# Warm-up matmuls on the tensor engine between the routing phase and the expert phase, with a wide bf16 view as their moving operand

A Trainium2 kernel in raw Bass, reviewed for correctness before it was run.

## The reference

~~~python
import numpy as np
import jax
import jax.numpy as jnp
def _softmax(x, axis=-1):
    return jax.nn.softmax(x, axis=axis)
def _gelu(x):
    return jax.nn.gelu(x, approximate=True)
def _silu(x):
    return jax.nn.silu(x)
def _sigmoid(x):
    return jax.nn.sigmoid(x)
def _layernorm(x, axis=-1, eps=1e-05):
    m = jnp.mean(x, axis=axis, keepdims=True)
    v = jnp.var(x, axis=axis, keepdims=True)
    return (x - m) / jnp.sqrt(v + eps)
def _scatter_add(tgt, idx, src, axis=0):
    return tgt.at[idx].add(src)
def _segment_sum(src, seg, n):
    return jax.ops.segment_sum(src, seg, n)
kernel_name = 'mk_flamingo_gated_d1_seqx_r8_79acd5'
def setup_inputs(seed: int=0):
    np.random.seed(seed)
    _w = jnp.asarray
    def _rec_inputs():
        import jax
        import jax.numpy as jnp
        _rk = jax.random.key(seed)
        x = -0.0002928 + 1 * jax.random.normal(jax.random.fold_in(_rk, 1), (2, 512, 128), jnp.float32)
        _lenS = 512 - jax.random.randint(jax.random.fold_in(_rk, 7), (2,), 0, max(1, 512 // 4) + 1, jnp.int32)
        _lenS2 = 154 - jax.random.randint(jax.random.fold_in(_rk, 8), (2,), 0, max(1, 154 // 4) + 1, jnp.int32)
        _ctx_1024P = jax.random.normal(jax.random.fold_in(_rk, 11), (2, 16, 128), jnp.float32)
        _ctx_1024c = jax.random.dirichlet(jax.random.fold_in(_rk, 511), 0.3 * jnp.ones((16,), jnp.float32), (2, 154))
        _ctx_1024t = jnp.einsum('bsk,bkd->bsd', _ctx_1024c, _ctx_1024P)
        _ctx_1024t = _ctx_1024t * jax.lax.rsqrt(jnp.mean(jnp.square(_ctx_1024t)) + 1e-12) * 0.953939
        ctx_1024 = -1.39393e-06 + 0.999914 * (_ctx_1024t + 0.3 * jax.random.normal(jax.random.fold_in(_rk, 611), (2, 154, 128), jnp.float32))
        _g = jax.random.normal(jax.random.fold_in(_rk, 9001), (2, 1), jnp.float32)
        _g = jnp.sign(_g) * jnp.maximum(jnp.abs(_g), 1.0) + (_g == 0) * 1.0
        g_xattn = _g[0]
        g_ffn = _g[1]
        return (x, ctx_1024, g_xattn, g_ffn)
    x, ctx_1024, g_xattn, g_ffn = _rec_inputs()
    def _L0_xattn_setup():
        import jax, jax.numpy as jnp
        import numpy as np
        EMBED_DIM = 128
        NUM_HEADS = 16
        HEAD_DIM = EMBED_DIM // NUM_HEADS
        key = jax.random.key(seed)
        ks = jax.random.split(key, 7)
        B, S, E = (2, 256, EMBED_DIM)
        scale = 1.0 / np.sqrt(E)
        return {'query': jax.random.normal(ks[0], (B, S, E), dtype=jnp.float32), 'key': jax.random.normal(ks[1], (B, S, E), dtype=jnp.float32), 'value': jax.random.normal(ks[2], (B, S, E), dtype=jnp.float32), 'Wq': jax.random.normal(ks[3], (E, E), dtype=jnp.float32) * scale, 'Wk': jax.random.normal(ks[4], (E, E), dtype=jnp.float32) * scale, 'Wv': jax.random.normal(ks[5], (E, E), dtype=jnp.float32) * scale, 'Wo': jax.random.normal(ks[6], (E, E), dtype=jnp.float32) * scale}
    _L0_xattn_all = _L0_xattn_setup()
    _L0_xattn_in = {k: v for k, v in _L0_xattn_all.items() if k in ('Wq', 'Wk', 'Wv', 'Wo')}
    del _L0_xattn_all
    def _L0_ffn_setup():
        import jax, jax.numpy as jnp
        import numpy as np
        DIM = 128
        N_EXPERTS = 8
        TOPK = 2
        CAPACITY_FACTOR = 1.25
        B, S = (2, 256)
        def _moe(x, Wr, W1, b1, W2, b2):
            Bsz, Sl, D = x.shape
            E = Wr.shape[1]
            T = Bsz * Sl
            capacity = max(1, int(T * CAPACITY_FACTOR / E))
            xt = x.reshape(T, D)
            probs_full = jax.nn.softmax(xt @ Wr, axis=-1)
            topv, topi = jax.lax.top_k(probs_full, TOPK)
            topv = topv / jnp.sum(topv, axis=-1, keepdims=True)
            onehot = jax.nn.one_hot(topi, E, dtype=x.dtype)
            rank = jnp.cumsum(onehot, axis=0)
            keep = (rank <= capacity).astype(x.dtype) * onehot
            w = jnp.einsum('tk,tke->te', topv, keep)
            h = jax.nn.gelu(jnp.einsum('td,edf->etf', xt, W1) + b1[:, None, :], approximate=False)
            y = jnp.einsum('etf,efd->etd', h, W2) + b2[:, None, :]
            out = jnp.einsum('te,etd->td', w, y)
            return out.reshape(Bsz, Sl, D)
        key = jax.random.key(seed)
        ks = jax.random.split(key, 6)
        D, E, F = (DIM, N_EXPERTS, 4 * DIM)
        x = jax.random.normal(ks[0], (B, S, D), dtype=jnp.float32)
        Wr = jax.random.normal(ks[1], (D, E), dtype=jnp.float32) * (1.0 / np.sqrt(D))
        W1 = jax.random.normal(ks[2], (E, D, F), dtype=jnp.float32) * (1.0 / np.sqrt(D))
        b1 = jnp.zeros((E, F), dtype=jnp.float32)
        W2 = jax.random.normal(ks[3], (E, F, D), dtype=jnp.float32) * (1.0 / np.sqrt(F))
        b2 = jnp.zeros((E, D), dtype=jnp.float32)
        return {'x': x, 'Wr': Wr, 'W1': W1, 'b1': b1, 'W2': W2, 'b2': b2}
    _L0_ffn_all = _L0_ffn_setup()
    _L0_ffn_in = {k: v for k, v in _L0_ffn_all.items() if k in ('Wr', 'W1', 'b1', 'W2', 'b2')}
    del _L0_ffn_all
    return {'x': x, 'ctx_1024': ctx_1024, 'g_xattn': g_xattn, 'g_ffn': g_ffn, 'L0_xattn_Wq': _L0_xattn_in['Wq'], 'L0_xattn_Wk': _L0_xattn_in['Wk'], 'L0_xattn_Wv': _L0_xattn_in['Wv'], 'L0_xattn_Wo': _L0_xattn_in['Wo'], 'L0_ffn_Wr': _L0_ffn_in['Wr'], 'L0_ffn_W1': _L0_ffn_in['W1'], 'L0_ffn_b1': _L0_ffn_in['b1'], 'L0_ffn_W2': _L0_ffn_in['W2'], 'L0_ffn_b2': _L0_ffn_in['b2']}
def reference(x, ctx_1024, g_xattn, g_ffn, L0_xattn_Wq, L0_xattn_Wk, L0_xattn_Wv, L0_xattn_Wo, L0_ffn_Wr, L0_ffn_W1, L0_ffn_b1, L0_ffn_W2, L0_ffn_b2):
    import jax
    import jax.numpy as jnp
    def _L0_xattn_ref(query, key, value, Wq, Wk, Wv, Wo):
        import jax, jax.numpy as jnp
        import numpy as np
        EMBED_DIM = 128
        NUM_HEADS = 16
        HEAD_DIM = EMBED_DIM // NUM_HEADS
        B, Sq, E = query.shape
        Sk = key.shape[1]
        H, D = (NUM_HEADS, HEAD_DIM)
        def split_heads(x, S):
            return x.reshape(B, S, H, D).transpose(0, 2, 1, 3)
        Q = split_heads(query @ Wq.T, Sq)
        K = split_heads(key @ Wk.T, Sk)
        V = split_heads(value @ Wv.T, Sk)
        scores = jnp.einsum('bhqd,bhkd->bhqk', Q, K) / jnp.sqrt(jnp.float32(D))
        causal = jnp.tril(jnp.ones((Sq, Sk), dtype=bool))
        scores = jnp.where(causal[None, None, :, :], scores, -jnp.inf)
        attn = jax.nn.softmax(scores, axis=-1)
        attn = jnp.nan_to_num(attn, nan=0.0)
        out = jnp.einsum('bhqk,bhkd->bhqd', attn, V)
        out = out.transpose(0, 2, 1, 3).reshape(B, Sq, E)
        return out @ Wo.T
    def _L0_ffn_ref(x, Wr, W1, b1, W2, b2):
        import jax, jax.numpy as jnp
        import numpy as np
        DIM = 128
        N_EXPERTS = 8
        TOPK = 2
        CAPACITY_FACTOR = 1.25
        B, S = (2, 256)
        def _moe(x, Wr, W1, b1, W2, b2):
            Bsz, Sl, D = x.shape
            E = Wr.shape[1]
            T = Bsz * Sl
            capacity = max(1, int(T * CAPACITY_FACTOR / E))
            xt = x.reshape(T, D)
            probs_full = jax.nn.softmax(xt @ Wr, axis=-1)
            topv, topi = jax.lax.top_k(probs_full, TOPK)
            topv = topv / jnp.sum(topv, axis=-1, keepdims=True)
            onehot = jax.nn.one_hot(topi, E, dtype=x.dtype)
            rank = jnp.cumsum(onehot, axis=0)
            keep = (rank <= capacity).astype(x.dtype) * onehot
            w = jnp.einsum('tk,tke->te', topv, keep)
            h = jax.nn.gelu(jnp.einsum('td,edf->etf', xt, W1) + b1[:, None, :], approximate=False)
            y = jnp.einsum('etf,efd->etd', h, W2) + b2[:, None, :]
            out = jnp.einsum('te,etd->td', w, y)
            return out.reshape(Bsz, Sl, D)
        return _moe(x, Wr, W1, b1, W2, b2)
    x = x + jnp.tanh(g_xattn[0]) * _L0_xattn_ref(_layernorm(x, axis=-1), ctx_1024, ctx_1024, L0_xattn_Wq, L0_xattn_Wk, L0_xattn_Wv, L0_xattn_Wo)
    x = x + jnp.tanh(g_ffn[0]) * _L0_ffn_ref(_layernorm(x, axis=-1), L0_ffn_Wr, L0_ffn_W1, L0_ffn_b1, L0_ffn_W2, L0_ffn_b2)
    return x
_drawn_inputs = setup_inputs
def setup_inputs(seed=0):
    import zlib
    import numpy as np
    out = dict(_drawn_inputs(seed))
    spreads = {'L0_ffn_b1': (0.0, 0.1), 'L0_ffn_b2': (0.0, 0.1)}
    factors = {}
    for name, (base, spread) in spreads.items():
        noise = np.random.default_rng([zlib.crc32(name.encode()), seed]).standard_normal(out[name].shape)
        drawn = base * np.exp(spread * noise) if base else spread * noise
        out[name] = jnp.asarray(drawn.astype(out[name].dtype))
    for name, factor in factors.items():
        out[name] = (out[name] * factor).astype(out[name].dtype)
    return out
~~~

## The kernel before

This version passed the check below.

Parts that the change does not touch are left out, as marked.

~~~python
from contextlib import ExitStack
import concourse.bass as bass
from concourse import mybir
F32 = mybir.dt.float32
F32R = mybir.dt.float32r
BF16 = mybir.dt.bfloat16
F16 = mybir.dt.float16
U32 = mybir.dt.uint32
ALU = mybir.AluOpType
ACT = mybir.ActivationFunctionType
AX = mybir.AxisListType
P = 128
B, S, D = 2, 512, 128
C = 154
H, HD = 16, 8
T = B * S
NT = T // P
QT = S // P
C1 = C - P
CP = P + 32
Q1 = S - P
E, F = 8, 512
FC = F // P
TOPK = 2
CAP = max(1, int(T * 1.25 / E))
SLOTS = TOPK * CAP
ST = -(-SLOTS // P)
LAST = SLOTS - (ST - 1) * P
ROW = 132
SCALE = float(HD) ** -0.5
NEG = -1e30
EPS = 1e-5
FAR = 8192.0
OW = HD + 1
NG = 4 * B
VW = 32
SPLIT_FIRST = 4
PRODUCTS = ((0, 0), (0, 1), (1, 0))
def groups_of_heads(qt):
    if qt == 0:
        return [(4 * n, 4, P) for n in range(4)]
    return [(0, 3, C), (3, 3, C), (6, 3, C), (9, 3, C), (12, 2, C), (14, 2, C)]
def build(nc, x, ctxT, gx, gf, wqT, wkT, wvT, woT, wr, w1, b1T, w2, b2T, out):
    with ExitStack() as stack:
        def sb(name, shape, dt=F32):
            return stack.enter_context(nc.sbuf_tensor(name, shape, dt))
        def psum(name, shape, dt=F32):
            return stack.enter_context(nc.psum_tensor(name, shape, dt))
        def sem(name):
            return stack.enter_context(nc.semaphore(name))
        slots = nc.dram_tensor("slots", (E * SLOTS, ROW), F32, kind="Internal").ap()
        results = nc.dram_tensor("results", (TOPK * T, D), F32, kind="Internal").ap()
        X = sb("X", [P, NT, D])
        CT = sb("CT", [P, B, P + 4 * 32])
        WQ, WK, WV, WO = (sb(n, [P, D]) for n in ("WQ", "WK", "WV", "WO"))
        WR = sb("WR", [P, E])
        W1 = sb("W1", [P, 2, F])
        B1 = sb("B1", [P, E, FC])
        W2 = sb("W2", [P, 2, FC, D])
        B2 = sb("B2", [P, E])
        G = sb("G", [P, 2])
        zeros = sb("zeros", [P, D])
        slot0 = sb("slot0", [P, ROW])
        identf = sb("identf", [P, P])
        identb = sb("identb", [P, P], BF16)
        identr = sb("identr", [P, P], F32R)
        head_mask = sb("head_mask", [P, 4, 4])
        block_mask = sb("block_mask", [P, 4])
        minus_raw = sb("minus_raw", [P, 4, 2])
        minus_one = sb("minus_one", [P, 1])
        pack_q = sb("pack_q", [P, 2, 4, 4, 4, HD], F32R)
        mask_q = sb("mask_q", [P, 4, P], BF16)
        mask_k0 = sb("mask_k0", [P, P], BF16)
        mask_k1 = sb("mask_k1", [P, 32], BF16)
        fold = sb("fold", [P, 4, OW])
        upto = sb("upto", [P, P], BF16)
        ones = sb("ones", [P, P], BF16)
        expert_no = sb("expert_no", [P, E])
        base = sb("base", [P, TOPK, E])
        choice_row = sb("choice_row", [P, ST])
        half = sb("half", [P, NT])
        stats = sb("stats", [P, NT, 6])
        mean_var = sb("mean_var", [P, NT, 2])
        rstd = sb("rstd", [P, NT])
        xn_all = sb("xn_all", [P, 2 * NT * D])
        xn = xn_all[:, 0:NT * D].rearrange("p (n d) -> p n d", n=NT)
        xnT = xn_all[:, NT * D:2 * NT * D].rearrange("p (b q) -> p b q", b=B)
        q_all = sb("q_all", [P, 2 * B * S], F32R)
        qT = q_all[:, :].rearrange("p (w b q) -> p w b q", w=2, b=B)
        kT = sb("kT", [P, B, CP])
        kT_part = sb("kT_part", [P, 2, B, CP], F32R)
        shared = sb("shared", [P, B * H * C + B * 4 * P], F32R)
        kTr = shared[:, 0:B * H * C].rearrange("p (b h k) -> p b h k", b=B, h=H)
        q_pack_all = sb("q_pack_all", [P, 4 * B * S], F32R)
        q_pack = q_pack_all[:, :].rearrange("p (i b q) -> p i b q", i=4, b=B)
        pack_k = q_pack_all[:, 0:2 * 4 * P].rearrange("p (w i j s d) -> p w i j s d", w=2, i=4, j=4, s=4)
        w1_all = sb("w1_all", [P, E * 2 * F], F32R)
        k_pack = w1_all[:, SPLIT_FIRST * 2 * F:SPLIT_FIRST * 2 * F + 4 * B * CP].rearrange(
            "p (i b k) -> p i b k", i=4, b=B)
        k1 = shared[:, B * H * C:B * H * C + B * 4 * P].rearrange("p (b i j k) -> p b i j k", b=B, i=4, j=4)
        v0 = sb("v0", [P, B, H, VW])
        v1 = sb("v1", [P, B, 4, 4, VW])
        top = sb("top", [P, QT, H, 4 * HD], F32R)
        p0_all = sb("p0_all", [P, 2 * 4 * S])
        p0 = p0_all[:, :].rearrange("p (t j q) -> p t j q", t=2, j=4)
        p1 = sb("p1", [P, 2, Q1])
        parts_all = sb("parts_all", [P, 2 * 2 * 4 * S], F16)
        pack_raw = parts_all[:, 0:2 * 2 * 2 * 4 * P].bitcast(F32).rearrange(
            "p (k w i j s d) -> p k w i j s d", k=2, w=2, i=4, j=4, s=4)
        w_late = p0_all[:, :].rearrange("p (e w f) -> p e w f", e=E - SPLIT_FIRST, w=2)
        oT = sb("oT", [P, 2, S])
        inv = sb("inv", [P, NG, QT, 4])
        attn = sb("attn", [P, QT, 4, 4, HD])
        attnT = CT[:, :, :].rearrange("p b k -> p (b k)")
        gate = sb("gate", [P, 2])
        x1 = X
        rows = sb("rows", [P, NT, ROW])
        rowsT = sb("rowsT", [P, S])
        logits = sb("logits", [P, NT, E])
        best = sb("best", [P, NT, E])
        best_at = sb("best_at", [P, NT, E], U32)
        chosen = sb("chosen", [P, NT, TOPK])
        onehot = sb("onehot", [P, NT, TOPK, E], BF16)
        diff = sb("diff", [P, NT])
        ediff = sb("ediff", [P, NT])
        weight = sb("weight", [P, NT, TOPK])
        picked = sb("picked", [P, NT * TOPK, E])
        rank = sb("rank", [P, NT * TOPK])
        first = sb("first", [P, NT * TOPK])
        over = sb("over", [P, NT * TOPK])
        slot_of = sb("slot_of", [P, NT * TOPK], U32)
        xs = parts_all[:, 0:2 * E * ST * ROW].bitcast(F32).rearrange("p (e n r) -> p e n r", e=E, n=ST)
        xsT = q_all[:, 0:2 * 2 * SLOTS].rearrange("p (t w s) -> p t w s", t=2, w=2)
        hT = p0_all[:, 0:2 * FC * SLOTS].rearrange("p (t c s) -> p t c s", t=2, c=FC)
        hT_part = shared[:, 0:2 * 2 * FC * SLOTS].rearrange("p (t w c s) -> p t w c s", t=2, w=2, c=FC)
        w1_part = w1_all[:, :].rearrange("p (e w f) -> p e w f", e=E, w=2)
        w2_low = sb("w2_low", [P, SPLIT_FIRST, 2, FC, D], F32R)
        w2_high = q_pack_all[:, 0:(E - SPLIT_FIRST) * 2 * FC * D].rearrange(
            "p (e w c d) -> p e w c d", e=E - SPLIT_FIRST, w=2, c=FC)
        def w1_whole(e):
            return W1[:, e % 2] if e < SPLIT_FIRST else w_late[:, e - SPLIT_FIRST, 0]
        def w2_whole(e):
            return W2[:, e % 2] if e < SPLIT_FIRST else w_late[:, e - SPLIT_FIRST, 1].rearrange(
                "p (c d) -> p c d", c=FC)
        def w2_part(e):
            return w2_low[:, e] if e < SPLIT_FIRST else w2_high[:, e - SPLIT_FIRST]
        y = p1[:, :, :].rearrange("p t (n d) -> p t n d", d=D)
        gelu_first = sb("gelu_first", [P, 1])
        yT = sb("yT", [P, 2, ST * P])
        result_of = sb("result_of", [P, E, ST], U32)
        yk = xn_all[:, :].rearrange("p (n k d) -> p n k d", k=TOPK, n=NT)
        fin = X
        sc = psum("sc", [P, 4, 512])
        sc1 = psum("sc1", [P, 512])
        av = psum("av", [P, 512])
        turn = [psum(f"turn{n}", [P, 512]) for n in range(2)]
        x_in = [sem(f"x_in{b}") for b in range(B)]
        ctx_in, ctx_rep, wk_in, wv_in, wq_in, wo_in, small_in = (
            sem(n) for n in ("ctx_in", "ctx_rep", "wk_in", "wv_in", "wq_in", "wo_in", "small_in"))
        w_in = [sem(f"w_in{e}") for e in range(E)]
        pool_step = sem("pool_step")
        zero_ready = sem("zero_ready")
        consts1, consts2, consts3 = sem("consts1"), sem("consts2"), sem("consts3")
        laid = sem("laid")
        vec_step = sem("vec_step")
        var_ready, rstd_ready, xn_ready = sem("var_ready"), sem("rstd_ready"), sem("xn_ready")
        kv_ps, kT_ready, v_ready = (sem(n) for n in ("kv_ps", "kT_ready", "v_ready"))
        minus_ready, k_packed_ps, k_packed = sem("minus_ready"), sem("k_packed_ps"), sem("k_packed")
        q_packed_ps, q_packed = sem("q_packed_ps"), sem("q_packed")
        kT_split, kTr_first, kTr_ready, k_ready = sem("kT_split"), sem("kTr_first"), sem("kTr_ready"), sem("k_ready")
        xnT_ps, xnT_ready, q_ps, q_high, q_ready = (
            sem(n) for n in ("xnT_ps", "xnT_ready", "q_ps", "q_high", "q_ready"))
        turn_full, turn_free = sem("turn_full"), sem("turn_free")
        pack_raw_ready, pack_ready = sem("pack_raw_ready"), sem("pack_ready")
        sc_full, sc_free, pv_done = sem("sc_full"), sem("sc_free"), sem("pv_done")
        oT_ready = sem("oT_ready")
        w_high, w_split, w_late_split = sem("w_high"), sem("w_split"), sem("w_late_split")
        fold_made = sem("fold_made")
        cleared = sem("cleared")
# ... lines 180 to 198 left out
        LATER = [(1, 0), (2, 0), (1, 1), (2, 1), (1, 2), (2, 2), (1, 3), (1, 4), (2, 3), (2, 4)]
        NPIECES = 4
        BESIDE = [(6, 0, 1), (7, 0, 2)]
        BEHIND = [(5, 0, 0), (7, 0, 3), (8, 0, 4)]
# ... lines 203 to 206 left out
        FIRST_HEADS = 6
# ... lines 208 to 211 left out
        turns = shares[0] * ["maximum"] + [("pack", 0)]
        for g in range(NG + 2):
            turns += ["maximum" for n in range(3) for _ in maxima_beside(g, n)]
            turns += [("fold", g - 2)] if g >= 2 else []
            turns += ["maximum" for _ in maxima_beside(g, 3)]
            turns += ["after" for when, _, _ in BESIDE if when == g]
            turns += [("pack", g + 1)] if g + 1 < NG else []
            turns += ["after" for when, _, _ in BEHIND if when == g]
        def fold_use(g):
# ... lines 221 to 223 left out
        def _(sp):
# ... lines 225 to 240 left out
            for e in range(E):
                if 2 <= e < SPLIT_FIRST:
                    sp.wait_ge(w_split, e - 1)
                if e == SPLIT_FIRST:
                    sp.wait_ge(pv_done, NG)
                sp.dma_start(w1_whole(e), w1[e]).then_inc(w_in[e], 16)
                sp.dma_start(w2_whole(e), w2[e].rearrange("(c p) d -> p c d", p=P)).then_inc(w_in[e], 16)
# ... lines 248 to 264 left out
        def _(pool):
# ... lines 266 to 293 left out
            def root(tiles, n):
                pool.wait_ge(var_ready, n)
                nc.gpsimd.tensor_tensor(rstd[:, slice(*tiles)], mean_var[:, slice(*tiles), 1],
                                        half[:, slice(*tiles)], ALU.pow).then_inc(rstd_ready, 1)
            step(pool.memset(mask_q[:, :, :], 0.0))
            pool.affine_select(out=mask_q[:, :, :], in_=mask_q[:, :, :], compare_op=ALU.is_ge, fill=NEG,
                               base=0, pattern=[[0, 4], [-1, P]], channel_multiplier=1)
            pool.tensor_copy(identr[:, :], identf[:, :])
            pool.tensor_copy(identb[:, :], identf[:, :]).then_inc(consts2, 1)
            root((0, QT), 1)
            pool.wait_ge(ctx_in, 32)
# ... lines 305 to 349 left out
            pool.iota(expert_no[:, :], pattern=[[1, E]], base=0, channel_multiplier=0,
                      allow_small_or_imprecise_dtypes=True)
            pool.iota(base[:, :, :], pattern=[[CAP, TOPK], [SLOTS, E]], base=-1, channel_multiplier=0,
                      allow_small_or_imprecise_dtypes=True)
            pool.memset(rows[:, :, D:ROW], 0.0)
            pool.memset(choice_row[:, 0:1], 0.0)
            step(pool.memset(choice_row[:, 1:ST], 1.0))
            step(pool.memset(choice_row[0:CAP - P, 1:2], 0.0))
            pool.iota(rows[:, :, D], pattern=[[TOPK * P, NT]], base=0, channel_multiplier=TOPK,
                      allow_small_or_imprecise_dtypes=True).then_inc(consts3, 1)
            def split_weights(n):
                e = n // 2
# ... lines 362 to 365 left out
                if n % 2:
                    last.then_inc(w_split, 1)
            for n in range(2 * SPLIT_FIRST):
                split_weights(n)
            root(blocks[0], 3)
# ... lines 371 to 392 left out
        def _(act):
# ... lines 394 to 397 left out
            def turned_rows(b):
                act.wait_ge(xnT_ps, b + 1)
                act.activation(xnT[:, b, :], sc[:, b, :], ACT.Copy).then_inc(xnT_ready, 1)
            def high_queries(b):
                act.wait_ge(q_ps, b + 1)
                act.activation(qT[:, 0, b, :], sc[:, 2 + b, :], ACT.Copy).then_inc(q_high, 1)
            def packing(n):
                act.wait_ge(pack_raw_ready, n + 1)
# ... lines 406 to 440 left out
            def copy_values(g):
# ... lines 442 to 444 left out
                act.activation(oT[:, g % 2, :], av[:, :], ACT.Copy).then_inc(oT_ready, 1)
            for g in range(NG):
                t = g % 2
                if g >= 2:
                    act.wait_ge(pv_done, g - 1)
                for pair in range(2):
                    heads = slice(2 * pair, 2 * pair + 2)
                    act.wait_ge(sc_full, 3 * g + pair + 1)
                    act.activation(p0[:, t, heads, :], sc[:, heads, :], ACT.Exp,
                                   scale=SCALE).then_inc(sc_free, 1)
                if g + 1 < NG:
                    pack(g + 1)
                act.wait_ge(sc_full, 3 * g + 3)
                act.activation(p1[:, t, :], sc1[:, 0:Q1], ACT.Exp, scale=SCALE).then_inc(sc_free, 1)
                if g >= 1:
                    copy_values(g - 1)
            copy_values(NG - 1)
            for e in range(SPLIT_FIRST, E):
                high_weights(e)
            for k, (t0, t1) in enumerate(blocks):
# ... lines 465 to 480 left out
            for e in range(E):
# ... lines 482 to 485 left out
                else:
                    act.wait_ge(w_late_split, E - SPLIT_FIRST)
                for c in range(FC):
                    act.wait_ge(h_ps, FC * e + c + 1)
                    act.activation(hT[:, e % 2, c, :], sc[:, c, 0:SLOTS], ACT.Gelu,
                                   bias=B1[:, e, c:c + 1]).then_inc(h_ready, 1)
                if e:
# ... lines 493 to 502 left out
        def _(pe):
# ... lines 504 to 516 left out
            pe.wait_ge(wk_in, 16)
            pe.matmul(sc1[:, 0:B * CP], WK[:, :], CT[:, :, 0:CP], start=True, stop=True).then_inc(kv_ps, 1)
            def queries(b):
                pe.wait_ge(xnT_ready, b + 1)
                pe.matmul(sc[:, 2 + b, :], WQ[:, :], xnT[:, b, :], start=True, stop=True).then_inc(q_ps, 1)
            def turn_rows(b):
                pe.wait_ge(xn_ready, b + 1)
                for t in range(QT):
                    mm = pe.transpose(sc[:, b, t * P:t * P + P], xn[:, QT * b + t, :], identf[:, :])
                mm.then_inc(xnT_ps, 1)
            pe.wait_ge(wq_in, 16)
# ... lines 528 to 542 left out
            def maxima(todo):
                for b, qt, h0, nh, keys in todo:
# ... lines 545 to 549 left out
                    mm = pe.matmul(o, qT[:, 0, b, qt * P:qt * P + P], kTr[:, b, h0:h0 + nh, 0:keys],
                                   start=True, stop=(qt >= 2), skip_group_check=True)
                    if qt == 0:
                        mm = pe.matmul(o, identb[:, :], mask_q[:, 0:nh, :], start=False, stop=True,
                                       skip_group_check=True)
                    if qt == 1:
                        mm = pe.matmul(o[:, :, P:C], identb[:, :], mask_q[:, 0:nh, 0:C1], start=False,
                                       stop=True, skip_group_check=True)
                    mm.then_inc(turn_full, 1)
            def pack_dims(b, i, ps):
                for part in range(2):
                    pe.matmul(ps, pack_q[:, part, i].rearrange("p j s d -> p (j s d)"), qT[:, part, b, :],
                              start=(part == 0), stop=False, skip_group_check=True)
            def pack_maxima(i, ps):
                for t in range(QT):
                    mm = pe.matmul(ps[:, t * P:t * P + P],
                                   top[:, t, 4 * i:4 * i + 4, :].rearrange("p j s -> p (j s)"), identr[:, :],
                                   start=False, stop=True, skip_group_check=True)
                return mm
            def scores(g, pair):
                b, i = divmod(g, 4)
                pe.wait_ge(q_packed, g + 1)
                if g:
                    pe.wait_ge(sc_free, 3 * g - 2 + pair)
                heads = (2 * pair, 2 * pair + 1)
                for j in heads:
                    q = slice(32 * j, 32 * j + 32)
                    pe.matmul(sc[:, j, :], k_pack[q, i, b, 0:P], q_pack[q, i, b, :], start=True, stop=False,
                              skip_group_check=True)
                for j in heads:
                    mm = pe.matmul(sc[:, j, 0:P], identb[:, :], mask_k0[:, :], start=False, stop=True,
                                   skip_group_check=True)
                mm.then_inc(sc_full, 1)
            def last_scores(g):
                b, i = divmod(g, 4)
                if g:
                    pe.wait_ge(sc_free, 3 * g)
                pe.matmul(sc1[:, 0:Q1], k1[:, b, i].rearrange("p j k -> p (j k)"), q_pack[:, i, b, P:S],
                          start=True, stop=False, skip_group_check=True)
                pe.matmul(sc1[:, 0:32], identb[:, :], mask_k1[:, :], start=False, stop=True,
                          skip_group_check=True).then_inc(sc_full, 1)
            def values(g):
                b, i = divmod(g, 4)
                if g:
                    pe.wait_ge(oT_ready, g)
                pe.wait_ge(sc_free, 3 * g + 3)
                for j in range(4):
                    pe.matmul(av[32 * j:32 * j + VW, :], v0[:, b, 4 * j + i, :], p0[:, g % 2, j, :],
                              start=True, stop=False, skip_group_check=True)
                pe.matmul(av[:, P:S], v1[:, b, i].rearrange("p j d -> p (j d)"), p1[:, g % 2, :],
                          start=False, stop=True, skip_group_check=True).then_inc(pv_done, 1)
            def fold_parts(g):
                pe.wait_ge(oT_ready, g + 1)
# ... lines 603 to 605 left out
                for t in range(QT):
                    mm = pe.matmul(ps[:, t * w:t * w + w], oT[:, g % 2, t * P:t * P + P],
                                   fold[:, :, :].rearrange("p j d -> p (j d)"), start=(t == 0), stop=True,
                                   skip_group_check=True)
                mm.then_inc(turn_full, 1)
                use_of["fold", g] = full[0]
            def post(k, n):
# ... lines 613 to 620 left out
                if n == 1:
# ... lines 622 to 624 left out
                    for c, t in zip(here, tiles):
                        q = t % QT * P
                        mm = pe.matmul(ps[:, c * D:c * D + D], attnT[:, q:q + P], WO[:, :],
                                       start=(c == 0), stop=True, skip_group_check=True)
                if n == 2:
                    pe.wait_ge(rows_ready, k + 1)
# ... lines 631 to 633 left out
                if n == 3:
# ... lines 635 to 637 left out
                    for c, t in zip(here, tiles):
                        q = t % QT * P
                        mm = pe.matmul(ps[:, c * E:c * E + E], rowsT[:, q:q + P], WR[:, :],
                                       start=(c == 0), stop=True, skip_group_check=True)
                if n == 4:
                    pe.wait_ge(onehot_ready, k + 1)
# ... lines 644 to 646 left out
                    for c, t in zip(here, tiles):
                        for u in range(t + 1):
                            mm = pe.matmul(ps[:, c * w:c * w + w], ones[:, :] if u < t else upto[:, :],
                                           onehot[:, u].rearrange("p k e -> p (k e)"),
                                           start=(c == 0 and u == 0), stop=(u == t), skip_group_check=True)
                mm.then_inc(turn_full, 1)
                use_of[n, k] = full[0]
# ... lines 654 to 659 left out
            def project_values():
                pe.wait_ge(wv_in, 16)
                pe.wait_ge(ctx_rep, B)
                pe.wait_ge(k_packed, 4)
                for b in range(B):
                    pe.matmul(av[:, b * D:b * D + D], CT[:, b, 0:P], WV[:, :], start=(b == 0), stop=True,
                              skip_group_check=True)
                for b in range(B):
                    mm = pe.matmul(av[:, (B + b) * D:(B + b) * D + D], CT[:, b, P:P + 128], WV[:, :],
                                   start=False, stop=True, skip_group_check=True)
                mm.then_inc(kv_ps, 1)
            turn_rows(1)
            pe.wait_ge(consts2, 1)
            pe.wait_ge(kTr_first, 1)
            pe.wait_ge(q_high, 1)
            maxima(maxima_first[:3])
            project_values()
            maxima(maxima_first[3:])
            queries(1)
            pe.wait_ge(pack_ready, 2)
            pe.wait_ge(q_ready, 1)
            pack(0)
            pe.wait_ge(k_ready, 1)
            pe.wait_ge(consts3, 1)
            pe.wait_ge(q_ready, 2)
            for g in range(NG + 2):
                if g == 0:
                    pe.wait_ge(kTr_ready, 1)
                if g == 2:
                    pe.wait_ge(kTr_ready, 2)
                maxima(maxima_beside(g, 0))
                if g < NG:
                    scores(g, 0)
                maxima(maxima_beside(g, 1))
                if g < NG:
                    scores(g, 1)
                maxima(maxima_beside(g, 2))
                if g < NG:
                    last_scores(g)
                if g >= 2:
                    fold_parts(g - 2)
                maxima(maxima_beside(g, 3))
                for when, k, n in BESIDE:
                    if when == g:
                        post(k, n)
                if g == 1:
                    pe.wait_ge(v_ready, 5)
                if 1 <= g <= NG:
                    values(g - 1)
                if g + 1 < NG:
                    pack(g + 1)
                if g == 3:
                    pe.wait_ge(k_ready, 2)
                for when, k, n in BEHIND:
                    if when == g:
                        post(k, n)
            for k, n in LATER:
                post(k, n)
            def gather(e):
                ps = turn[e % 2]
                pe.wait_ge(xs_in[e], 32)
                if e == 0:
                    pe.wait_ge(turn_free, full[0])
                if e > 1:
                    pe.wait_ge(xsT_ready, e - 1)
                for n in range(ST):
                    m = P if n < ST - 1 else LAST
                    mm = pe.transpose(ps[:, n * P:n * P + m], xs[0:m, e, n, 0:D], identf[0:m, 0:m])
                mm.then_inc(xsT_ps, 1)
            def up(e):
                if e < SPLIT_FIRST:
                    pe.wait_ge(w_split, e + 1)
                else:
                    pe.wait_ge(w_late_split, e - SPLIT_FIRST + 1)
                pe.wait_ge(xsT_ready, e + 1)
                if e == 0:
                    pe.wait_ge(sc_free, 3 * NG)
                for c in range(FC):
                    if e:
                        pe.wait_ge(h_ready, FC * (e - 1) + c + 1)
                    for wp, xp in PRODUCTS:
                        mm = pe.matmul(sc[:, c, 0:SLOTS], w1_part[:, e, wp, c * P:c * P + P],
                                       xsT[:, e % 2, xp, :], start=(wp == xp == 0), stop=(wp == 1))
                    mm.then_inc(h_ps, 1)
            def down(e):
                ps = (sc1, av)[e % 2][:, 0:SLOTS]
                if e >= 2:
                    pe.wait_ge(y_ready, e - 1)
                for c in range(FC):
                    if c % 2 == 0:
                        pe.wait_ge(h_split, 2 * e + c // 2 + 1)
                    for wp, hp in PRODUCTS:
                        mm = pe.matmul(ps, w2_part(e)[:, wp, c, :], hT_part[:, e % 2, hp, c, :],
                                       start=(c == 0 and wp == hp == 0), stop=(c == FC - 1 and wp == 1))
                mm.then_inc(yT_ps, 1)
            def turn_results(e):
                pe.wait_ge(yT_ready, e + 1)
                pe.wait_ge(padded, 1)
                for n in range(ST):
                    mm = pe.transpose((sc1, av)[e % 2][:, n * P:n * P + P], yT[:, e % 2, n * P:n * P + P],
                                      identf[:, :])
                mm.then_inc(y_ps, 1)
            gather(0)
            for e in range(E):
                if e + 1 < E:
                    gather(e + 1)
                up(e)
                if e >= 2:
                    turn_results(e - 2)
                if e:
                    down(e - 1)
            turn_results(E - 2)
            down(E - 1)
            turn_results(E - 1)
        @block.vector
        def _(dve):
            steps, uses, banks, norms = [0], [0], [0], [0]
            def step(ins):
                steps[0] += 1
                ins.then_inc(vec_step, 1)
                dve.wait_ge(vec_step, steps[0])
            def bank():
                uses[0] += 1
                dve.wait_ge(turn_full, uses[0])
                banks[0] += 1
                return turn[(banks[0] - 1) % 2]
            def pass_bank():
                banks[0] += 1
            def statistics(tiles, src):
                for t in range(*tiles):
                    last = dve.bn_stats(stats[:, t, :], src[:, t, :])
                step(last)
                for t in range(*tiles):
                    last = dve.bn_aggr(mean_var[:, t, :], stats[:, t, :])
                step(last)
                v = mean_var[:, slice(*tiles), 1]
                dve.tensor_scalar(v, v, EPS, None, ALU.add).then_inc(var_ready, 1)
            def layernorm(tiles, src, dst, ready):
                norms[0] += 1
                dve.wait_ge(rstd_ready, norms[0])
                for t in range(*tiles):
                    last = dve.tensor_scalar(dst[:, t, 0:D], src[:, t, :], mean_var[:, t, 0:1],
                                             rstd[:, t:t + 1], ALU.subtract, ALU.mult)
                last.then_inc(ready, 1)
            def maxima(todo):
                for b, qt, h0, nh, keys in todo:
                    ps = bank()
                    dve.tensor_reduce(top[:, qt, h0:h0 + nh, 3 * HD],
                                      ps[:, 0:nh * keys].rearrange("p (h k) -> p h k", h=nh),
                                      AX.X, ALU.max).then_inc(turn_free, 1)
            def normalise(g):
                ps = bank()[:, 0:QT * 4 * OW].rearrange("p (t j d) -> p t j d", t=QT, j=4)
                step(dve.reciprocal(inv[:, g], ps[:, :, :, HD]))
                dve.tensor_tensor(attn[:, :, g % 4], ps[:, :, :, 0:HD],
                                  inv[:, g].unsqueeze(3).to_broadcast([P, QT, 4, HD]),
                                  ALU.mult).then_inc(turn_free, 1)
            def copy_turned(dst, k):
                t0, t1 = blocks[k]
                ps = bank()
                dve.tensor_copy(dst[:, t0 % QT * P:t0 % QT * P + (t1 - t0) * P],
                                ps[:, 0:(t1 - t0) * P]).then_inc(turn_free, 1)
            def residual(k):
                tiles = slice(*blocks[k])
                ps = bank()
                dve.wait_ge(gate_ready, 1)
                dve.scalar_tensor_tensor(x1[:, tiles, :].rearrange("p t d -> p (t d)"),
                                         ps[:, 0:(tiles.stop - tiles.start) * D], gate[:, 0:1],
                                         X[:, tiles, :].rearrange("p t d -> p (t d)"),
                                         ALU.mult, ALU.add).then_inc(turn_free, 1)
                dve.wait_ge(turn_free, uses[0])
                statistics(blocks[k], x1)
            def choose(k):
                t0, t1 = blocks[k]
                n = t1 - t0
                cols = slice(TOPK * t0, TOPK * t1)
                ps = bank()
                dve.tensor_copy(logits[:, t0:t1, :].rearrange("p t e -> p (t e)"),
                                ps[:, 0:n * E]).then_inc(turn_free, 1)
                dve.wait_ge(turn_free, uses[0])
                for t in range(t0, t1):
                    last = dve.max(best[:, t, :], logits[:, t, :])
                step(last)
                for t in range(t0, t1):
                    last = dve.max_index(best_at[:, t, :], best[:, t, :], logits[:, t, :])
                step(last)
                step(dve.tensor_copy(chosen[:, t0:t1, :], best_at[:, t0:t1, 0:TOPK]))
                dve.wait_ge(consts3, 2)
                oh = onehot[:, t0:t1].rearrange("p t k e -> p (t k) e")
                dve.tensor_tensor(oh, expert_no[:, :].unsqueeze(1).to_broadcast([P, n * TOPK, E]),
                                  chosen[:, t0:t1, :].rearrange("p t k -> p (t k)").unsqueeze(2)
                                  .to_broadcast([P, n * TOPK, E]), ALU.is_equal).then_inc(onehot_ready, 1)
                dve.tensor_tensor(diff[:, t0:t1], best[:, t0:t1, 1], best[:, t0:t1, 0],
                                  ALU.subtract).then_inc(diff_ready, 1)
                dve.wait_ge(onehot_ready, k + 1)
                step(dve.tensor_tensor(picked[:, cols, :].rearrange("p (t k) e -> p t (k e)", k=TOPK),
                                       oh.rearrange("p (t k) e -> p t (k e)", k=TOPK),
                                       base[:, :, :].rearrange("p k e -> p (k e)").unsqueeze(1)
                                       .to_broadcast([P, n, TOPK * E]), ALU.mult))
                step(dve.tensor_reduce(first[:, cols], picked[:, cols, :], AX.X, ALU.add))
            def place(k):
                t0, t1 = blocks[k]
                cols = slice(TOPK * t0, TOPK * t1)
                ps = bank()
# ... lines 863 to 891 left out
            def low_queries(b):
                dve.wait_ge(q_high, b + 1)
                dve.tensor_tensor(qT[:, 1, b, :], sc[:, 2 + b, :], qT[:, 0, b, :],
                                  ALU.subtract).then_inc(q_ready, 1)
            low_queries(0)
# ... lines 897 to 900 left out
            def after(k, n):
# ... lines 902 to 909 left out
                if n == 4:
                    place(k)
            for g in range(NG + 2):
                for n in range(3):
                    maxima(maxima_beside(g, n))
                if g >= 2:
                    normalise(g - 2)
                if g + 1 < NG:
                    maxima(maxima_beside(g, 3))
                for when, k, n in BESIDE:
                    if when == g:
                        after(k, n)
                if g + 1 < NG:
                    pass_bank()
                if (g, 0, 1) in BESIDE:
# ... lines 925 to 958 left out
            dve.memset(yT[:, :, SLOTS:ST * P], 0.0).then_inc(padded, 1)
            for e in range(SPLIT_FIRST, E):
                dve.wait_ge(w_high, e - SPLIT_FIRST + 1)
                dve.tensor_tensor(w1_part[:, e, 1], w1_whole(e), w1_part[:, e, 0], ALU.subtract)
                dve.tensor_tensor(w2_part(e)[:, 1], w2_whole(e), w2_part(e)[:, 0],
                                  ALU.subtract).then_inc(w_late_split, 1)
            low_rows(0)
            for e in range(E):
# ... lines 967 to 993 left out
def kernel(x, ctx_1024, g_xattn, g_ffn, L0_xattn_Wq, L0_xattn_Wk, L0_xattn_Wv, L0_xattn_Wo,
# ... lines 995 to 1016 left out
    for name, a in arrays.items():
        arrays[name] = a = np.ascontiguousarray(a)
        args.append(nc.dram_tensor(name, a.shape, mybir.dt.from_np(a.dtype), kind="ExternalInput").ap())
    out = nc.dram_tensor("out", (T, D), F32, kind="ExternalOutput").ap()
# ... lines 1021 to 1024 left out
~~~

## The change

After the attention and routing work, the tensor engine sits idle while tokens are scattered to expert slots and fetched back, so its clock gate can drop to half rate before the expert matmuls begin. The change issues 14 dense bf16 matmuls of 512 columns in that gap, held until the late expert weights are split so that they run close to the first gather. They multiply the bf16 identity by an existing 512-column constant and write to the four score banks, which are free by then. Their results are thrown away, because the up-projection restarts every bank.

~~~diff
--- before.py
+++ after.py
@@ -34,8 +34,9 @@
 OW = HD + 1
 NG = 4 * B
 VW = 32
 SPLIT_FIRST = 4
+WARM = 14
 PRODUCTS = ((0, 0), (0, 1), (1, 0))
 def groups_of_heads(qt):
     if qt == 0:
         return [(4 * n, 4, P) for n in range(4)]
@@ -70,8 +71,9 @@
         minus_one = sb("minus_one", [P, 1])
         pack_q = sb("pack_q", [P, 2, 4, 4, 4, HD], F32R)
         mask_q = sb("mask_q", [P, 4, P], BF16)
         mask_k0 = sb("mask_k0", [P, P], BF16)
+        upto_wide = mask_q[:, :, :].rearrange("p h k -> p (h k)")
         mask_k1 = sb("mask_k1", [P, 32], BF16)
         fold = sb("fold", [P, 4, OW])
         upto = sb("upto", [P, P], BF16)
         ones = sb("ones", [P, P], BF16)
@@ -758,8 +760,13 @@
                 for n in range(ST):
                     mm = pe.transpose((sc1, av)[e % 2][:, n * P:n * P + P], yT[:, e % 2, n * P:n * P + P],
                                       identf[:, :])
                 mm.then_inc(y_ps, 1)
+            pe.wait_ge(sc_free, 3 * NG)
+            pe.wait_ge(w_late_split, E - SPLIT_FIRST)
+            for n in range(WARM):
+                pe.matmul(sc[:, n % 4, :], identb[:, :], upto_wide[:, :], start=True, stop=True,
+                          skip_group_check=True)
             gather(0)
             for e in range(E):
                 if e + 1 < E:
                     gather(e + 1)
~~~

## The check

The check is the build for the chip, then a run in the instruction-level simulator with its race detector on. The run must end, and the outputs must be finite and agree with the reference within bounds. The ways it can end:

A. it passes
B. a data race: two accesses to the same memory (SBUF, PSUM or DRAM) that nothing orders, a PSUM bank conflict among them
C. a semaphore race: a wait that different increments can meet, or an increment or clear that is not ordered with a wait and can change what the wait sees
D. deadlock or hang: instructions wait on each other for ever, whether the build finds the cycle, the simulator stops, or the run times out
E. NaN or inf turns up in an output or on the way
F. wrong values: finite, but they differ from the reference by more than the check allows
G. a read of memory that was never written or still holds another tile's data, or an access out of bounds
H. the build refuses the kernel: no space, an operand or instruction that the hardware rules do not allow, or a check of the builder such as low-precision accumulation
I. the chip stops the program with an error

## The review, before the run

The change adds two waits and 14 matmuls to the tensor queue just before `gather(0)`. No memory is allocated: `upto_wide` is a flattened view of `mask_q`.

**Deadlock through the earlier wait (least trusted place).** `pe.wait_ge(w_late_split, E - SPLIT_FIRST)` wants 4. It now stands before gather(0), gather(1) and up(0).
- The increments come from the vector loop over e = 4..7, one each, total 4. That loop comes before `low_rows(0)` in vector order, and `low_rows(0)` is the first visible vector work that needs gathered rows.
- The loop waits on `w_high`, from `high_weights(e)`. ScalarE runs these right after `copy_values(NG - 1)`, ahead of its expert loop.
- The late weights are loaded after `sp.wait_ge(pv_done, NG)`. PE's 8 `values` calls all come earlier in its queue.
- Vector work before the loop uses the banks filled by `post`. The whole `LATER` loop is already issued above the new code.
- ScalarE already waits for the same count before its first `hT` write, so up(1), which needs `h_ready`, depended on it before. The hidden vector lines before `dve.memset(yT...)` are the only remaining doubt.

**sc banks, earlier users.** ScalarE increments `sc_free` three times per group: two pair Exps and one for sc1. That makes 24 over 8 groups, and `pe.wait_ge(sc_free, 3 * NG)` asks for 24, so every score read has finished before the first warm-up write. The early users (`turned_rows`, `high_queries`, `low_queries`) were already ordered before the first scores by `q_ready` and the packing chain. `post`, `fold` and `gather` use the turn banks. The down products and result transposes use sc1 and av, which are other banks.

**sc banks, later users.** Each warm-up matmul fills one 2 KiB bank (512 fp32) with start and stop both true. Banks 0 and 1 are written four times, banks 2 and 3 three times, all by PE in program order. up(0) then begins each bank with `start=(wp == xp == 0)`. The Trainium skill's PSUM page says that such a start clears the written-bits of the whole bank over the written quadrants and overwrites. The Gelu reads only `sc[:, c, 0:SLOTS]`, 320 columns that up has just rewritten, after `h_ps`. Columns 320..511 keep warm-up data that nobody reads. No stale sum can enter.

**Semaphores.** `sc_free` is raised by ScalarE alone and `w_late_split` by VectorE alone. The new waits add no increment and no clear. The later waits in `up` become redundant but stay true. The warm-up matmuls increment nothing, so the counts of `turn_full`, `xsT_ps` and `h_ps` do not shift.

**Operand reads.** `mask_q` is written by the Pool memset and `affine_select`, and `identb` by a Pool copy, all before `consts2`. PE has waited on `consts2`, and `maxima` already multiplies this same pair. The buffer declarations show no other view over `mask_q`, so it is not reused. Its 4 × 128 bf16 elements are contiguous, and the flattened view reads exactly 512 written columns.

**Shapes and rules.** The stationary operand is [128,128] bf16, the moving operand [128,512] bf16, the output [128,512] fp32 in one bank. This is within the 512-column limit, and the dtypes match.

**Numerics.** -1e30 fits bf16 and fp32. Each output is one value times 1 plus zeros times finite values, so it is 0 or about -1e30, never inf or NaN. It is overwritten before any read.

**Race detector.** ScalarE's first expert read follows an `h_ps` increment on a later PE instruction, the same ordering the unsignalled partial products rely on. PE is the only engine in the sc banks during the burst.

Chances: A 93%, B 2%, C 1%, D 2%, E 0.5%, F 0.5%, G 0.5%, H 0.4%, I 0.1%.

Forecast: A.

## The result

The version passed the check. It also gave the right result on a Trainium2 chip.

## An earlier try

An earlier version of this change failed with a semaphore race:

~~~text
SemaphoreRace: PE (I-1247) waits for semaphore $163 sent >= 192, which can be met by Pool (I-277) (incremented it to 16), Pool (I-280) (incremented it to 32), Pool (I-283) (incremented it to 48), Pool (I-286) (incremented it to 64), Pool (I-289) (incremented it to 80), Pool (I-296) (incremented it to 96), Pool (I-299) (incremented it to 112), Pool (I-302) (incremented it to 128), Pool (I-306) (incremented it to 144), Pool (I-309) (incremented it to 160), Pool (I-312) (incremented it to 176), Pool (I-315) (incremented it to 192) and also by Pool (I-289) (incremented it to 80), Pool (I-296) (incremented it to 96), Pool (I-299) (incremented it to 112), Pool (I-302) (incremented it to 128), Pool (I-306) (incremented it to 144), Pool (I-309) (incremented it to 160), Pool (I-312) (incremented it to 176), Pool (I-315) (incremented it to 192), Pool (I-319) (incremented it to 208), Pool (I-322) (incremented it to 224), Pool (I-325) (incremented it to 240), Pool (I-328) (incremented it to 256): on hardware the wait may pass after either.
~~~

From that version to this one:

~~~diff
--- before.py
+++ after.py
@@ -29,20 +29,19 @@
 ROW = 132
 SCALE = float(HD) ** -0.5
 NEG = -1e30
 EPS = 1e-5
 FAR = 8192.0
 OW = HD + 1
 NG = 4 * B
 VW = 32
 SPLIT_FIRST = 4
-WARM = 18
-WARM_AFTER = 12
+WARM = 14
 PRODUCTS = ((0, 0), (0, 1), (1, 0))
 def groups_of_heads(qt):
     if qt == 0:
         return [(4 * n, 4, P) for n in range(4)]
     return [(0, 3, C), (3, 3, C), (6, 3, C), (9, 3, C), (12, 2, C), (14, 2, C)]
 def build(nc, x, ctxT, gx, gf, wqT, wkT, wvT, woT, wr, w1, b1T, w2, b2T, out):
     with ExitStack() as stack:
         def sb(name, shape, dt=F32):
             return stack.enter_context(nc.sbuf_tensor(name, shape, dt))
@@ -757,19 +756,19 @@
                 mm.then_inc(yT_ps, 1)
             def turn_results(e):
                 pe.wait_ge(yT_ready, e + 1)
                 pe.wait_ge(padded, 1)
                 for n in range(ST):
                     mm = pe.transpose((sc1, av)[e % 2][:, n * P:n * P + P], yT[:, e % 2, n * P:n * P + P],
                                       identf[:, :])
                 mm.then_inc(y_ps, 1)
             pe.wait_ge(sc_free, 3 * NG)
-            pe.wait_ge(sent, 16 * WARM_AFTER)
+            pe.wait_ge(w_late_split, E - SPLIT_FIRST)
             for n in range(WARM):
                 pe.matmul(sc[:, n % 4, :], identb[:, :], upto_wide[:, :], start=True, stop=True,
                           skip_group_check=True)
             gather(0)
             for e in range(E):
                 if e + 1 < E:
                     gather(e + 1)
                 up(e)
                 if e >= 2:
~~~

## Which parts matter

Each of these was run through the same check:

- the change without its part at lines 762 to 762 (from `gather(0)`) of the kernel before: passed the check

## Why

The added instructions are two waits and 14 matmuls in PE's queue, just before `gather(0)`. They raise no semaphore, so no later count moves. Four places carried the risk.

**The second wait.** The earlier try decides this one. It waited `pe.wait_ge(sent, 16 * WARM_AFTER)`, which is 12 × 16 = 192.
- The race report lists 16 Pool instructions that step `$163` by 16, up to 256. It says that the 12 from I-277 to I-315 can meet the wait, and so can the 12 from I-289 to I-328.
- The number 192 therefore names no particular set of transfers. The matmuls read only `identb` and `upto_wide`, yet the ambiguous wait was refused all the same.
- The passing version waits on `w_late_split` for `E - SPLIT_FIRST` = 4. Only the vector loop `for e in range(SPLIT_FIRST, E)` is shown raising it, once per trip for e = 4, 5, 6, 7.
- Four is thus the whole count, and one in-order engine produces it. No other set of increments can meet the wait.
- `WARM` also went from 18 to 14, but the report names only the semaphore.

**Deadlock.**
- The waiter is PE, after the whole `LATER` loop and before `gather(0)`.
- The holder is the vector split loop, which stands before `low_rows(0)` in vector order and waits on `w_high`.
- `high_weights(e)` follows `copy_values(NG - 1)` in ScalarE order. The late weight loads follow `sp.wait_ge(pv_done, NG)`, and PE's `values` calls are already issued.
- Nothing in this chain needs `gather(0)`. A wait for 5 would never have been met (not run). A burst placed before `LATER` could have closed a cycle, because the vector engine takes banks from `post` (not run).

**The `sc` banks.**
- Earlier reads: ScalarE raises `sc_free` three times per group over 8 groups, so `pe.wait_ge(sc_free, 3 * NG)` waits for all 24.
- The same order also seems to follow from `w_late_split`, since `high_weights` comes after the last Exp on ScalarE. Dropping the first wait alone is not run.
- Later writes: `up` begins each bank with `start=(wp == xp == 0)`. The Trainium skill's page on PSUM says that such a start clears the bank's written-bits over the written quadrants and overwrites.
- On a chip, without that start, values near -1e30 would have been added into the expert sums (not run).
- The Gelu reads `sc[:, c, 0:SLOTS]`, 320 columns, after `h_ps`. Columns 320 to 511 are not read after the burst in the lines shown.

**Operands.** `mask_q` is 4 × 128 contiguous bf16 columns. It is finished before `consts2`, and `maxima` already used it with `identb`. The fill `NEG` is finite, so zero times it is zero. An infinite fill would have made NaN in the products (not run).

The run without the added block passed too. It keeps only a constant and an unused view, so it says little beyond confirming that those are inert. The evidence does not show whether the burst saves time, nor what a wait for 256 on `sent` would have done.

## On a chip

The version gave the right result on a Trainium2 chip, so correctness there rests on that run. Whether the burst keeps the PE clock at full rate is not shown: the Trainium skill's TensorE page says the gate watches a free-running activity window of about 3.4 µs, and no timing is given here.

## The review in hindsight

The review forecast A and was right. The deciding step was to count the new wait against its only source: "vector loop over e = 4..7, one each, total 4", together with "`w_late_split` by VectorE alone". That is the property the earlier try lacked: its wait took 12 of at least 16 Pool increments.

The deadlock trace was also sound. It placed the split loop before `low_rows(0)` and the `LATER` loop before the burst, and it marked the unseen vector lines as the remaining doubt. The bank argument (24 for `sc_free`, a fresh start in `up`) was counted out.

One small flaw: "ScalarE already waits for the same count before its first `hT` write" is stated as fact, although the printed wait sits in an `else` whose condition is not shown. The claim is likely, because `hT` and `w_late` are both views of `p0_all`, and naming that would have been the better support. The forecast did not depend on it.

## What to carry to other kernels

When a wait is added only to place work in time, check it as strictly as one that guards data: the race detector refuses it if different increments can meet it. A partial count on a semaphore shared by several transfers in flight does not say which have finished; the full count of a semaphore that one in-order engine alone raises does. Then put the new wait in code order and follow its source back, to see that nothing there needs an instruction now standing behind it. If the added work writes scratch into PSUM, find the later `start` that restarts each bank before anyone reads it.
